# A change to a kernel

A Trainium2 kernel in raw Bass. Each change is traced through the code before it is run; then its result is given, and at the end why.

## The inputs

From the reference program:

~~~python
kernel_name = 'mk_xattn_ffn_d2_seqx_r4_f8dcd1'
~~~

The reference program's inputs, by name, type and shape:

~~~text
x: float32 [64, 128, 256]
ctx_1024: float32 [64, 128, 256]
L0_xattn_Wq: float32 [256, 1024]
L0_xattn_Wkv: float32 [256, 2048]
L0_xattn_Wo: float32 [1024, 256]
L0_xattn_ln1_w: float32 [256]
L0_xattn_ln1_b: float32 [256]
L0_xattn_ln2_w: float32 [256]
L0_xattn_ln2_b: float32 [256]
L0_ffn_router_w: float32 [16, 256]
L0_ffn_correction_bias: float32 [16]
L0_ffn_gate_w: float32 [16, 256, 64]
L0_ffn_up_w: float32 [16, 256, 64]
L0_ffn_down_w: float32 [16, 64, 256]
L0_ffn_shared_gate_w: float32 [512, 256]
L0_ffn_shared_up_w: float32 [512, 256]
L0_ffn_shared_down_w: float32 [256, 512]
L1_ffn_w1: float32 [1024, 256]
L1_ffn_conv_w: float32 [1024, 1, 3]
L1_ffn_conv_b: float32 [1024]
L1_ffn_w2: float32 [256, 1024]
~~~

## The kernel

This version passes the check below. Parts that the changes do not touch are left out, as marked.

~~~python
from contextlib import ExitStack
import numpy as np
from concourse import mybir
F32 = mybir.dt.float32
F32R = mybir.dt.float32r
BF16 = mybir.dt.bfloat16
F16 = mybir.dt.float16
ALU = mybir.AluOpType
ACT = mybir.ActivationFunctionType
AX = mybir.AxisListType
P = 128
SEQS, TOK, DIM = 64, 128, 256
KD = DIM // P
# ... lines 14 to 16 left out
ROUTED = EXPERTS * HID
GROUPS, PICK_GROUPS, PICK = 4, 2, 4
CONV_HID = 1024
# ... lines 20 to 22 left out
GB = 4
NG = SEQS // GB
class Stage:
# ... lines 26 to 31 left out
    def sems(self, *names):
        return [self.sem(n) for n in names]
    def sb(self, n, shape, dt=F32):
        return self.ctx.enter_context(self.nc.sbuf_tensor(f"{self.name}_{n}", shape, dt))
    def bank(self, n, dt=F32):
        return self.ctx.enter_context(
            self.nc.psum_tensor(f"{self.name}_{n}", [P, 2048 // mybir.dt.size(dt)], dt))
# ... lines 39 to 47 left out
def attention(nc, dve_step, pool_step, x_all, ident, half, x, ctx, wq, wkv, wo, ln_cols):
# ... lines 49 to 56 left out
    STAGES, PER_STAGE = 4, INNER // DIM
    FREE_XC = (SEQS - STAGES * PER_STAGE) // XC
    MO = INNER // P
    with Stage(nc, "attention") as st:
# ... lines 61 to 63 left out
        cols = st.sb("ln_cols", [P, 4, KD])
        ctx_sb = st.sb("ctx", [P, 2, DIM])
        lat = st.sb("latents", [P, 2, DIM])
        raw = st.sb("raw_stats", [P, 4, 6])
# ... lines 68 to 88 left out
        ctx_loaded, cols_loaded = st.sems("ctx_loaded", "cols_loaded")
        const_made, w_split = st.sems("const_made", "weights_split")
        stats_made, rstd_made, normed = st.sems("stats_made", "rstd_made", "normed")
        turned_in, kv_scaled, kv_high, kv_split = st.sems("turned_in", "kv_scaled", "kv_high", "kv_split")
        q_made, q_high, q_split = st.sems("q_made", "q_high", "q_split")
        k_made, k_high, k_split = st.sems("k_made", "k_high", "k_split")
        v_made, v_copied = st.sems("v_made", "v_copied")
        scored, maxed, exped = st.sems("scored", "maxed", "exponentials_made")
        inverted, divided, divided_last = st.sems("sums_inverted", "divided", "divided_last_heads")
        p_turned, p_copied_a, p_copied_b = st.sems("probs_turned", "probs_copied_a", "probs_copied_b")
        weighed, att_high, att_split = st.sems("values_weighed", "att_high", "att_split")
        out_made, x_added = st.sems("out_made", "x_added")
# ... lines 101 to 109 left out
        def stage_of(n):
            first = SEQS - (n % STAGES + 1) * PER_STAGE
# ... lines 112 to 151 left out
        def sp_program(sp):
            load_x(sp, 0)
            sp.dma_start(cols[:, :, :], ln_cols).then_inc(cols_loaded, 16)
            def load_ctx(p):
                if p:
                    sp.wait_ge(turned_in, 2 * p)
                sp.dma_start(ctx_sb[:, :, :], ctx[2 * p:2 * p + 2].rearrange("b t d -> t b d")
                             ).then_inc(ctx_loaded, 16)
            def load_weight(n):
                if n >= STAGES:
                    sp.wait_ge(w_split, n - STAGES + 1)
                sp.dma_start(stage_of(n), staged[n][0]).then_inc(stage_loaded[n % STAGES], 16)
# ... lines 164 to 171 left out
            sp.wait_ge(w_split, WO)
# ... lines 173 to 176 left out
        def pe_program(pe):
# ... lines 178 to 182 left out
            def turn_inputs(b):
                p, e = divmod(b, 2)
                bank = take_proj("in", b)
# ... lines 186 to 204 left out
            def project_q(g):
                p, i = divmod(g, QUADS)
                bank = take_proj("q", g)
# ... lines 208 to 215 left out
            def project_k(c):
                g, m = divmod(c, 2)
                p, i = divmod(g, QUADS)
                bank = take_proj("k", c)
# ... lines 220 to 228 left out
            def project_v(c):
                pj, e, t = c // 4, c // 2 % 2, c % 2
                p, j = divmod(pj, 2)
                bank = take_proj("v", c)
# ... lines 233 to 236 left out
                three_pass(bank[:, :], kv_of(p, (t, e)), columns(wkv_p, w, w + OCT)).then_inc(v_made, 1)
# ... lines 238 to 279 left out
            def output(b):
                e = b % 2
                pe.wait_ge(att_split, b // 2 * PER_PAIR + 2 * (QUADS - 1) + e + 1)
                if not b:
                    pe.wait_ge(w_split, WO)
                bank = take_proj("out", b)
                n = 0
                for m in range(MO):
                    for l, r in ((attT_hi, 0), (attT_hi, 1), (attT_lo, 0)):
                        made = pe.matmul(bank[:, 0:DIM], l[:, e, m, :], wo_p[r][:, m, :],
                                         start=n == 0, stop=n == 3 * MO - 1)
                        n += 1
                made.then_inc(out_made, 1)
# ... lines 293 to 316 left out
        def act_program(act):
            def split_inputs(b):
# ... lines 319 to 325 left out
                for k in range(KD):
# ... lines 327 to 333 left out
                    act.activation(kv_hi[p % 2][:, k, :, e, :], kv_full[k][:, :, :], ACT.Copy).then_inc(kv_high, 1)
# ... lines 335 to 341 left out
            def high_k(c):
# ... lines 343 to 345 left out
                act.activation(k_hi[c % 3][:, :, :].rearrange("p e t -> p (e t)"), proj_of("k", c)[:, :],
                               ACT.Copy, scale=1.0).then_inc(k_high, 1)
# ... lines 348 to 364 left out
            def copy_probs(n):
# ... lines 366 to 368 left out
                act.copy(probT[:, 0:2].rearrange("p h t c -> p (h t c)"), turned[0][:, :]).then_inc(p_copied_a, 1)
            def high_heads(n):
# ... lines 371 to 374 left out
                act.activation(attT_hi[:, e, QT * i:QT * i + QT, :].rearrange("p m t -> p (m t)"),
                               heads_out[:, 0:QT * TOK], ACT.Copy).then_inc(att_high, 1)
# ... lines 377 to 398 left out
        def dve_program(dve):
# ... lines 400 to 414 left out
            def norm_a(p):
                xs, cs, ls = pair(p)
                if 2 * p % XC == 0:
                    dve.wait_ge(x_loaded[2 * p // XC], 16)
                dve.wait_ge(ctx_loaded, 16 * (p + 1))
                stats(xs + cs, mv[0])
            def norm_b(p):
                xs, cs, ls = pair(p)
# ... lines 423 to 427 left out
            def norm_c(p):
                xs, cs, ls = pair(p)
# ... lines 430 to 456 left out
            def divide(n):
                dve.wait_ge(exped, n + 1)
                dve.reciprocal(inv[:, n % 2, :], sums[:, n % 2, :]).then_inc(inverted, 1)
# ... lines 460 to 474 left out
            def add_out(b):
                dve.wait_ge(out_made, b + 1)
                dve.tensor_tensor(x_all[:, b, :], x_all[:, b, :], proj_of("out", b)[:, 0:DIM], ALU.add
                                  ).then_inc(x_added, 1)
# ... lines 479 to 507 left out
        def pool_program(pool):
# ... lines 509 to 513 left out
            def inverse_std(p, i, n):
                pool.wait_ge(stats_made, 2 * p + i + 1)
                pool_step(pool, pool.tensor_scalar(var_eps[i][:, 0:n], mv[i][:, 0:n, 1], EPS, None, ALU.add))
                pool.tensor_tensor(rstd[i][:, 0:n], var_eps[i][:, 0:n], half[:, 0:n], ALU.pow
                                   ).then_inc(rstd_made, 1)
# ... lines 519 to 548 left out
def experts(nc, dve_step, pool_step, x_all, ident, half, router, bias, gate, up, down, s_gate, s_up, s_down):
    TILES = ROUTED // P
    STILES = SHARED // P
    STAGES = 3
    with Stage(nc, "experts") as st:
# ... lines 554 to 560 left out
        raw = st.sb("raw_stats", [P, GB, 6])
# ... lines 562 to 572 left out
        silu = [st.sb(f"silu{i}", [P, GB * TOK]) for i in range(2)]
# ... lines 574 to 595 left out
        out_ps = [st.bank(f"out{i}") for i in range(2)]
        small_loaded = st.sem("small_loaded")
        stage_loaded = [st.sem(f"stage_loaded{i}") for i in range(STAGES)]
        below_made, select_made, w_split = st.sems("below_made", "select_made", "weights_split")
        stats_made, rstd_made = st.sems("stats_made", "rstd_made")
        normed, turned, xT_copied, xT_high, xT_split = st.sems("normed", "turned", "xT_copied", "xT_high", "xT_split")
        logits_made, tanh_made, routed = st.sems("logits_made", "tanh_made", "routed")
        comb_turned, comb_ready = st.sems("combine_turned", "combine_ready")
        gate_made, silu_made, spread_made, up_made = st.sems("gate_made", "silu_made", "spread_made", "up_made")
        silu_weighed, hid_weighed, hid_high, hid_split = st.sems("silu_weighed", "hidden_weighed", "hidden_high",
                                                                 "hidden_split")
        down_made, out_added = st.sems("down_made", "out_added")
# ... lines 608 to 631 left out
        def sp_program(sp):
            sp.dma_start(router_w[:, :, :], router.rearrange("(k p) n -> p k n", p=P)).then_inc(small_loaded, 16)
            sp.dma_start(bias_w[:, :], bias).then_inc(small_loaded, 16)
            for n, (src, buf, hi, lo) in enumerate(staged):
                if n >= STAGES:
                    sp.wait_ge(w_split, n - STAGES + 1)
                sp.dma_start(buf, src).then_inc(stage_loaded[n % STAGES], 16)
        def pe_program(pe):
            def turn(g, k):
                pe.wait_ge(normed, g + 1)
                if k:
                    pe.wait_ge(xT_copied, 2 * g + 1)
                elif g:
                    pe.wait_ge(comb_ready, g)
                for i in range(GB):
                    made = pe.transpose(misc[:, i * P:(i + 1) * P], xn[:, i, k * P:(k + 1) * P], ident[:, :])
                made.then_inc(turned, 1)
# ... lines 649 to 726 left out
        def act_program(act):
            def copy_x(g, k):
# ... lines 729 to 734 left out
                act.copy(xT[:, k, :], misc[:, :]).then_inc(xT_copied, 1)
            def high_x(g):
# ... lines 737 to 740 left out
                act.activation(xT_hi[s][:, :, :], xT[:, :, :], ACT.Copy).then_inc(xT_high, 1)
# ... lines 742 to 747 left out
            def copy_weights(g):
                act.wait_ge(comb_turned, g + 1)
                if g >= 2:
                    act.wait_ge(spread_made, TILES * (g - 1))
                act.activation(combT[g % 2][:, :], misc[0:2 * EXPERTS, :], ACT.Copy).then_inc(comb_ready, 1)
            def gate_silu(n):
# ... lines 754 to 757 left out
                act.activation(silu[s][:, :], g_ps[s][:, :], ACT.Silu).then_inc(silu_made, 1)
            def high_hidden(n):
# ... lines 760 to 762 left out
                act.activation(hid_hi[n % 3][:, :], weighed[n % 2], ACT.Copy).then_inc(hid_high, 1)
# ... lines 764 to 780 left out
        def dve_program(dve):
# ... lines 782 to 862 left out
            def weigh_hidden(n):
                s = n % 2
                dve.wait_ge(silu_made, n + 1)
                if is_routed(n):
                    dve.wait_ge(spread_made, spreads(n) + 1)
                    tt(silu[s][:, :], silu[s][:, :], c_ps[:, :], ALU.mult).then_inc(silu_weighed, 1)
# ... lines 869 to 872 left out
                tt(weighed[s], silu[s][:, :], u_ps[s][:, :], ALU.mult).then_inc(hid_weighed, 1)
            def add_out(g):
                dve.wait_ge(down_made, per * (g + 1))
                for i in range(2):
                    xs = x_all[:, GB * g + 2 * i:GB * g + 2 * i + 2, :].rearrange("p b d -> p (b d)")
# ... lines 878 to 895 left out
        def pool_program(pool):
# ... lines 897 to 907 left out
            def inverse_std(g):
                pool.wait_ge(stats_made, g + 1)
                pool_step(pool, pool.tensor_scalar(var_eps[:, :], mv[:, :, 1], EPS, None, ALU.add))
                pool.tensor_tensor(rstd[:, :], var_eps[:, :], half[:, :], ALU.pow).then_inc(rstd_made, 1)
# ... lines 912 to 936 left out
def distances(nc, dve_step, pool_step, x_all, ident, half, ctx, ctxT, dist):
    with Stage(nc, "distance") as st:
        ctx_sb = [st.sb(f"ctx{i}", [P, GB, DIM]) for i in range(3)]
# ... lines 940 to 943 left out
        raw = st.sb("raw_stats", [P, GB, 6])
# ... lines 945 to 954 left out
        loaded = [st.sem(f"ctx_loaded{i}") for i in range(3)]
        stored = [st.sem(f"dist_stored{i}") for i in range(2)]
        ones_made, stats_made, rstd_made, normed = st.sems("ones_made", "stats_made", "rstd_made", "normed")
        x_turned, x_copied, x_squared, ctx_squared = st.sems("x_turned", "x_copied", "x_squared", "ctx_squared")
        multiplied, clamped, rooted = st.sems("multiplied", "clamped", "rooted")
        def sp_program(sp):
            def fetch(g):
                s = g % 3
                if g >= 3:
                    sp.wait_ge(multiplied, g - 2)
                    sp.wait_ge(ctx_squared, GB * (g - 2))
# ... lines 966 to 972 left out
            for g in range(NG + 1):
                if g:
                    sp.wait_ge(rooted, g)
# ... lines 976 to 979 left out
            for s in range(2):
                sp.wait_ge(stored[s], 16 * (NG // 2))
        def pe_program(pe):
            def turn(g):
                pe.wait_ge(normed, g + 1)
                for k in range(KD):
                    if g:
                        pe.wait_ge(x_squared, 2 * g - 1 + k)
                    for i in range(GB):
                        made = pe.transpose(turned[k][:, i * P:(i + 1) * P], xn[g % 2][:, i, k * P:(k + 1) * P],
                                            ident[:, :])
                    made.then_inc(x_turned, 1)
            def multiply(g):
# ... lines 993 to 999 left out
                for i in range(GB):
                    cols = slice(i * TOK, (i + 1) * TOK)
# ... lines 1002 to 1039 left out
        def dve_program(dve):
# ... lines 1041 to 1057 left out
            def copy_x(g):
                s = g % 2
                for k in range(KD):
# ... lines 1061 to 1063 left out
                    dve.tensor_scalar(xT[s][:, k, :], turned[k][:, :], -2.0, None, ALU.mult).then_inc(x_copied, 1)
# ... lines 1065 to 1099 left out
def align(nc, dve_step, pool_step, dist, entries):
# ... lines 1101 to 1106 left out
    with Stage(nc, "align") as st:
# ... lines 1108 to 1116 left out
        edges_set, row_made, gathered = st.sems("edges_set", "row_made", "entries_gathered")
# ... lines 1118 to 1131 left out
        def dve_program(dve):
# ... lines 1133 to 1154 left out
            for i in range(N):
# ... lines 1156 to 1163 left out
                dve.tensor_tensor_scan(cost[lanes[h], k + 1, 1:], out, cost[lanes[h], k + 1, 1:], BIG, ALU.min,
                                       ALU.add).then_inc(row_made, 1)
# ... lines 1166 to 1169 left out
            for i in reversed(range(N)):
                h, k = i % 2, i // 2
                dve_step(dve, dve.scalar_tensor_tensor(junk[lanes[h], 1:], columns[lanes[h], 0, 1:],
                                                       path[lanes[h], i + 1:i + 2], rise[lanes[h], k, 1:], ALU.is_le,
                                                       ALU.mult, accum_out=path[lanes[1 - h], i:i + 1]))
# ... lines 1175 to 1181 left out
def conv_ffn(nc, dve_step, pool_step, x_all, ident, half, ctx, entries, w1T, w2T, conv_w, conv_b, out):
    TILES = CONV_HID // P
    NT = NG * TILES
    with Stage(nc, "conv") as st:
        w1q = st.sb("w1_ternary", [P, KD, CONV_HID], F32R)
        w2q = st.sb("w2_ternary", [P, TILES, DIM], BF16)
        w_sb = st.sb("w_stage", [P, 2, KD * CONV_HID])
        absum = st.sb("abs_sum", [P, 2])
        w_mean = st.sb("w_mean", [P, 2])
        w_inv = st.sb("w_inv", [P, 2])
        ones = st.sb("ones", [P, P])
        cw = st.sb("conv_w", [P, TILES, 3])
        cb = st.sb("conv_b", [P, TILES])
        ctx_sb = [st.sb(f"ctx{i}", [P, GB, DIM]) for i in range(2)]
# ... lines 1196 to 1200 left out
        path_sb = [st.sb(f"path{i}", [P, GB, TOK]) for i in range(2)]
        raw = st.sb("raw_stats", [P, GB, 6])
# ... lines 1203 to 1206 left out
        shift = st.sb("shift", [P, GB])
        xn = st.sb("xn", [P, GB, DIM])
        amax = st.sb("x_absmax", [P, GB])
        inv1 = st.sb("x_inv", [P, GB])
        q1 = st.sb("x_scale", [P, GB])
        x_unit = st.sb("x_unit", [P, GB])
# ... lines 1213 to 1231 stand in the diff
        ones_made, ramp_made, bounds_made, bounds_copied = st.sems("ones_made", "ramp_made", "bounds_made",
                                                                   "bounds_copied")
        w_summed, w_total, mean_made, w_inverted, w_scaled, w_ternary = st.sems(
            "weights_summed", "weights_total", "mean_made", "weights_inverted", "weights_scaled", "weights_ternary")
        middles_made, gap_made, path_made, expanded, x_added = st.sems("middles_made", "gap_made", "path_made",
                                                                       "expanded", "x_added")
        stats_made, rstd_made = st.sems("stats_made", "rstd_made")
        normed, units_made, scaled_up, whole, quantised = st.sems("normed", "x_units_made", "x_scaled_up", "x_whole",
                                                                  "x_quantised")
# ... lines 1241 to 1254 stand in the diff
            sp.dma_start(w_sb[:, 1, :].rearrange("p (m n) -> p m n", m=TILES), w2T.rearrange("(m p) n -> p m n", p=P)
                         ).then_inc(w_loaded, 16)
            sp.dma_start(cw[:, :, :], conv_w).then_inc(w_loaded, 16)
# ... lines 1258 to 1264 stand in the diff
                sp.wait_ge(finished, 2 * g + 2)
                sp.dma_start(out[GB * g:GB * g + GB].rearrange("b t d -> t b d"), x_out[g % 2][:, :, :]
                             ).then_inc(stored[g % 2], 16)
            load_ctx(0)
# ... lines 1269 to 1278 stand in the diff
            def weight_total():
                pe.wait_ge(w_summed, 1)
                pe.wait_ge(ones_made, 1)
                pe.matmul(b_ps[:, 0:2], ones[:, :], absum[:, :], start=True, stop=True).then_inc(w_total, 1)
            def turn_entries():
                for n in range(2):
# ... lines 1285 to 1310 stand in the diff
            def hidden(n):
                g, m = divmod(n, TILES)
                s = g % 2
                ps = h_ps[n % 3]
                if not m:
                    pe.wait_ge(x_ready, 2 * g + 2)
                if not n:
# ... lines 1318 to 1384 stand in the diff
                    act.wait_ge(ones_made, 1)
                    act.wait_ge(middles_made, 1)
                if g >= 2:
                    act.wait_ge(path_made, g - 1)
                for i in range(GB):
# ... lines 1390 to 1403 stand in the diff
                act.wait_ge(rstd_made, g + 1)
                if g:
                    act.wait_ge(x_turned, 2 * g)
                for i in range(GB):
                    made = act.activation(xn[:, i, :], x_all[:, GB * g + i, :], ACT.Identity, scale=rstd[:, i:i + 1],
                                          bias=shift[:, i:i + 1])
                made.then_inc(normed, 1)
            def scale_weights():
                act.wait_ge(w_inverted, 1)
                for n in range(2):
                    act.activation(w_sb[:, n, :], w_sb[:, n, :], ACT.Copy, scale=w_inv[:, n:n + 1], bias=ROUND
                                   ).then_inc(w_scaled, 1)
            def scale_up(g):
                act.wait_ge(units_made, g + 1)
                for i in range(GB):
                    made = act.activation(xn[:, i, :], xn[:, i, :], ACT.Copy, scale=q1[:, i:i + 1], bias=ROUND)
                made.then_inc(scaled_up, 1)
            def scale_down(g):
                act.wait_ge(whole, g + 1)
                for i in range(GB):
                    made = act.activation(xn[:, i, :], xn[:, i, :], ACT.Copy, scale=x_unit[:, i:i + 1])
                made.then_inc(quantised, 1)
            def leading_part(g, k):
                s = g % 2
                act.wait_ge(x_turned, 2 * g + k + 1)
                if g >= 2:
                    act.wait_ge(h_made, TILES * (g - 1))
                act.activation(xT_hi[s][:, k, :], t_ps[:, :], ACT.Copy).then_inc(turned_high, 1)
            def middle(n):
                m, r = n % TILES, n % 3
                act.wait_ge(h_made, n + 1)
                if n >= 3:
                    act.wait_ge(silu_done, n - 2)
# ... lines 1437 to 1443 stand in the diff
                                   scale=cw[:, m, 2:3]).then_inc(side_made, 1)
# ... lines 1445 to 1459 stand in the diff
                if g >= 2:
# ... lines 1461 to 1499 stand in the diff
                for n in range(2):
                    made = dve.tensor_reduce(absum[:, n:n + 1], w_sb[:, n, :], AX.X, ALU.add,
                                             apply_absolute_value=True)
                made.then_inc(w_summed, 1)
                dve.wait_ge(w_total, 1)
                dve.tensor_scalar(w_mean[:, :], b_ps[:, 0:2], 1.0 / (DIM * CONV_HID), 1e-5, ALU.mult, ALU.max
                                  ).then_inc(mean_made, 1)
                dve.wait_ge(mean_made, 1)
                dve.reciprocal(w_inv[:, :], w_mean[:, :]).then_inc(w_inverted, 1)
            def weight_ternary(n, dst):
                w = w_sb[:, n, :]
                dve.wait_ge(w_scaled, n + 1)
                dve_step(dve, dve.tensor_scalar(w, w, ROUND, 1.0, ALU.subtract, ALU.min))
                dve.tensor_scalar(dst, w, -1.0, None, ALU.max).then_inc(w_ternary, 1)
            def middles():
                dve.wait_ge(bounds_copied, 1)
                dve_step(dve, dve.tensor_tensor(off_middle[:, :], bounds[:, 0, :], bounds[:, 1, :], ALU.add))
# ... lines 1517 to 1533 stand in the diff
            def quant_c(g):
                dve.wait_ge(normed, g + 1)
                dve_step(dve, dve.tensor_reduce(amax[:, :], xn[:, :, :], AX.X, ALU.max, apply_absolute_value=True))
                dve_step(dve, dve.tensor_scalar(inv1[:, :], amax[:, :], 1e-5, 1.0 / 127.0, ALU.max, ALU.mult))
                dve.reciprocal(q1[:, :], inv1[:, :])
                dve.tensor_scalar(x_unit[:, :], inv1[:, :], w_mean[:, 0:1], None, ALU.mult).then_inc(units_made, 1)
# ... lines 1540 to 1542 left out
            def trailing_part(g, k):
                s = g % 2
                dve.wait_ge(turned_high, 2 * g + k + 1)
                dve.tensor_tensor(xT_lo[s][:, k, :], t_ps[:, :], xT_hi[s][:, k, :].bitcast(F32), ALU.subtract
                                  ).then_inc(x_ready, 1)
            def taps(n):
# ... lines 1549 to 1618 stand in the diff
                      allow_small_or_imprecise_dtypes=True).then_inc(ramp_made, 1)
            def inverse_std(g):
                pool.wait_ge(stats_made, g + 1)
                if g:
                    pool.wait_ge(normed, g)
                pool.tensor_scalar(neg_mean[:, :], mv[:, :, 0], -1.0, None, ALU.mult)
                pool_step(pool, pool.tensor_scalar(var_eps[:, :], mv[:, :, 1], EPS, None, ALU.add))
                pool_step(pool, pool.tensor_tensor(rstd[:, :], var_eps[:, :], half[:, :], ALU.pow))
                pool.tensor_tensor(shift[:, :], neg_mean[:, :], rstd[:, :], ALU.mult).then_inc(rstd_made, 1)
# ... lines 1628 to 1639 stand in the diff
                pool.wait_ge(out_weighed, 2 * g + half_ + 1)
                pool.tensor_tensor(x_out[s][:, rows, :], x_out[s][:, rows, :],
# ... lines 1642 to 1657 stand in the diff
            block.scalar(act_program)
            block.vector(dve_program)
            block.gpsimd(pool_program)
def build(nc, x, ctx, ctxT, wq, wkv, wo, ln_cols, router, bias, gate, up, down, s_gate, s_up, s_down,
          w1T, w2T, conv_w, conv_b, out):
    dist = nc.dram_tensor("dist", (SEQS, TOK, TOK), F32, kind="Internal").ap()
    dve_step, pool_step = Steps(nc, "dve_step"), Steps(nc, "pool_step")
    with nc.sbuf_tensor("x_all", [P, SEQS, DIM], F32) as x_all, \
            nc.sbuf_tensor("ident", [P, P], F32) as ident, nc.sbuf_tensor("minus_half", [P, 4], F32) as half:
        attention(nc, dve_step, pool_step, x_all, ident, half, x, ctx, wq, wkv, wo, ln_cols)
        experts(nc, dve_step, pool_step, x_all, ident, half, router, bias, gate, up, down, s_gate, s_up, s_down)
        distances(nc, dve_step, pool_step, x_all, ident, half, ctx, ctxT, dist)
        with nc.sbuf_tensor("path_entries", [SEQS, TOK + 1], F32) as entries:
            align(nc, dve_step, pool_step, dist, entries)
            conv_ffn(nc, dve_step, pool_step, x_all, ident, half, ctx, entries, w1T, w2T, conv_w, conv_b, out)
def kernel(**inputs):
# ... lines 1674 to 1677 left out
    arrays = {
# ... lines 1679 to 1688 left out
        "gate": a["L0_ffn_gate_w"].transpose(1, 0, 2).reshape(DIM, ROUTED),
        "up": a["L0_ffn_up_w"].transpose(1, 0, 2).reshape(DIM, ROUTED),
        "down": a["L0_ffn_down_w"].reshape(ROUTED, DIM),
# ... lines 1692 to 1707 left out
~~~

## The check

Each version is built for the chip and then run in the instruction-level simulator with its race detector on. The run must end, and the outputs must be finite and agree with the reference within bounds. A version can fail by a data race, a semaphore race, a deadlock, NaN or inf, wrong values, a read of memory that it has not written, or a refusal by the build. The simulator fills memory that was never written with NaN and refuses most reads of bytes that still belong to an earlier tile.

## Change 1, to the kernel above

~~~diff
--- before.py
+++ after.py
@@ -1213,19 +1213,20 @@
         xT_hi, xT_lo = ([st.sb(f"xT_{n}{i}", [P, KD, GB * TOK], F32R) for i in range(2)] for n in ("hi", "lo"))
         acc = [st.sb(f"acc{i}", [P, GB, TOK]) for i in range(3)]
         side = [st.sb(f"side{i}", [P, GB, TOK]) for i in range(2)]
-        act_h = [st.sb(f"act_h{i}", [P, TILES, GB * TOK + 16])[:, :, 0:GB * TOK] for i in range(2)]
-        hmax = st.sb("h_absmax_part", [P, GB * TOK])
+        act_h = [st.sb(f"act_h{i}", [P, TILES, GB * TOK]) for i in range(2)]
+        hmax = st.sb("h_absmax_part", [P, GB, TILES])
         amax2 = st.sb("h_absmax", [P, GB])
         inv2 = [st.sb(f"h_inv{i}", [P, GB]) for i in range(2)]
         q2 = st.sb("h_scale", [P, GB])
-        q2_b = st.sb("h_scale_b", [P, GB * TOK])
+        q2_b = [st.sb(f"h_scale_b{i}", [P, GB * TOK]) for i in range(2)]
         hq = [st.sb(f"hq{i}", [P, TILES, GB * TOK], BF16) for i in range(2)]
         x_out = [st.sb(f"x_out{i}", [P, GB, DIM]) for i in range(2)]
         ex_ps = st.bank("expand")
         t_ps = st.bank("turned")
         b_ps = st.bank("broadcast")
         h_ps = [st.bank(f"h_ps{i}") for i in range(3)]
-        o_ps = [st.bank(f"out_ps{i}") for i in range(2)]
+        o_ps = st.bank("out_ps")
+        hT_ps = st.bank("hidden_turned")
         w_loaded = st.sem("weights_loaded")
         ctx_loaded = [st.sem(f"ctx_loaded{i}") for i in range(2)]
         stored = [st.sem(f"out_stored{i}") for i in range(2)]
@@ -1241,14 +1242,20 @@
         x_turned, turned_high, x_ready = st.sems("x_turned", "turned_high", "x_ready")
         h_made, mid_made, conv_done, silu_done = st.sems("hidden_made", "middle_made", "conv_done", "silu_done")
         side_made, side_added = st.sems("side_made", "side_added")
-        h_maxed, max_turned, q2_made, q2_turned, q2_copied = st.sems("hidden_maxed", "max_turned", "q2_made",
-                                                                     "q2_turned", "q2_copied")
+        h_turned, h_maxed, q2_made, q2_turned, q2_copied = st.sems("hidden_turned", "hidden_maxed", "q2_made",
+                                                                   "q2_turned", "q2_copied")
         h_scaled, hq_ready = st.sems("h_scaled", "hq_ready")
         out_made, out_weighed, finished = st.sems("out_made", "out_weighed", "finished")
         def quant_tile_in(n):
             t = n - TILES - 5
             return divmod(t, TILES) if 0 <= t < NT else None
-        STEPS = range((NG + 2) * TILES)
+        def live(g):
+            return 0 <= g < NG
+        def on_dve(g, m):
+            return g == NG - 1 and m % 2 == 1
+        def pool_scaled(g, m):
+            return TILES * g + (m // 2 + 1 if g == NG - 1 else m + 1)
+        STEPS = range((NG + 2) * TILES + 4)
         def sp_program(sp):
             sp.dma_start(w_sb[:, 0, :].rearrange("p (k n) -> p k n", k=KD), w1T.rearrange("(k p) n -> p k n", p=P)
                          ).then_inc(w_loaded, 16)
@@ -1258,7 +1265,7 @@
             sp.dma_start(cb[:, :], conv_b).then_inc(w_loaded, 16)
             def load_ctx(g):
                 if g >= 2:
-                    sp.wait_ge(expanded, g - 1)
+                    sp.wait_ge(expanded, 2 * (g - 1))
                 sp.dma_start(ctx_sb[g % 2][:, :, :], ctx[GB * g:GB * g + GB].rearrange("b t d -> t b d")
                              ).then_inc(ctx_loaded[g % 2], 16)
             def store(g):
@@ -1269,10 +1276,10 @@
             load_ctx(1)
             for n in STEPS:
                 g, m = divmod(n, TILES)
-                if 2 <= g and m == 7:
-                    store(g - 2)
-                if g + 2 < NG and m == 3:
+                if m == 0 and 2 <= g + 2 < NG:
                     load_ctx(g + 2)
+                if m == 3 and live(g - 3):
+                    store(g - 3)
             for s in range(2):
                 sp.wait_ge(stored[s], 16 * (NG // 2))
         def pe_program(pe):
@@ -1285,26 +1292,24 @@
                     made = pe.transpose(ex_ps[:, n * SEQS:(n + 1) * SEQS], entries[:, 1 - n:1 - n + TOK],
                                         ident[0:SEQS, 0:SEQS])
                 made.then_inc(bounds_made, 1)
-            def expand(g):
-                s = g % 2
-                pe.wait_ge(ctx_loaded[s], 16 * (g // 2 + 1))
-                pe.wait_ge(path_made, g + 1)
-                if g:
-                    pe.wait_ge(x_added, g)
-                    pe.wait_ge(x_ready, 2 * g)
+            def expand(g, half_):
+                s = g % 2
+                if not half_:
+                    pe.wait_ge(ctx_loaded[s], 16 * (g // 2 + 1))
+                    pe.wait_ge(path_made, g + 1)
+                if g or half_:
+                    pe.wait_ge(x_added, 2 * g + half_)
                 else:
                     pe.wait_ge(bounds_copied, 1)
-                for bank, first in ((ex_ps, 0), (t_ps, 2)):
-                    for i in range(2):
-                        made = pe.matmul(bank[:, i * DIM:(i + 1) * DIM], path_sb[s][:, first + i, :],
-                                         ctx_sb[s][:, first + i, :], start=True, stop=True)
+                for i in range(2):
+                    b = 2 * half_ + i
+                    made = pe.matmul(ex_ps[:, i * DIM:(i + 1) * DIM], path_sb[s][:, b, :], ctx_sb[s][:, b, :],
+                                     start=True, stop=True)
                 made.then_inc(expanded, 1)
             def turn(g, k):
                 pe.wait_ge(quantised, g + 1)
-                if k:
-                    pe.wait_ge(x_ready, 2 * g + 1)
-                else:
-                    pe.wait_ge(x_added, g + 1)
+                if g or k:
+                    pe.wait_ge(x_ready, 2 * g + k)
                 for i in range(GB):
                     made = pe.transpose(t_ps[:, i * P:(i + 1) * P], xn[:, i, k * P:(k + 1) * P], ident[:, :])
                 made.then_inc(x_turned, 1)
@@ -1318,67 +1323,75 @@
                     pe.wait_ge(w_ternary, 1)
                 if n >= 3:
                     pe.wait_ge(conv_done, n - 2)
+                    if (n - 3) % 2:
+                        pe.wait_ge(side_made, (n - 3) // 2 + 1)
                 for k in range(KD):
                     for part in (xT_hi, xT_lo):
                         made = pe.matmul(ps[:, :], w1q[:, k, m * P:(m + 1) * P], part[s][:, k, :],
                                          start=k == 0 and part is xT_hi, stop=k == KD - 1 and part is xT_lo)
                 made.then_inc(h_made, 1)
-            def turn_max(g):
-                pe.wait_ge(h_maxed, 2 * g + 2)
+            def turn_hidden(n):
+                g, m = divmod(n, TILES)
+                pe.wait_ge(silu_done, n + 1)
+                if n:
+                    pe.wait_ge(h_maxed, n)
+                for i in range(GB):
+                    made = pe.transpose(hT_ps[:, i * P:(i + 1) * P], act_h[g % 2][:, m, i * TOK:(i + 1) * TOK],
+                                        ident[:, :])
+                made.then_inc(h_turned, 1)
+            def spread_scale(g):
+                pe.wait_ge(q2_made, g + 1)
                 if g:
                     pe.wait_ge(q2_copied, g)
                 else:
                     pe.wait_ge(mean_made, 1)
                 for i in range(GB):
-                    made = pe.transpose(b_ps[:, i * TOK:(i + 1) * TOK], hmax[:, i * TOK:(i + 1) * TOK], ident[:, :])
-                made.then_inc(max_turned, 1)
-            def spread_scale(g):
-                pe.wait_ge(q2_made, g + 1)
-                for i in range(GB):
                     made = pe.transpose(b_ps[:, i * TOK:(i + 1) * TOK], q2[:, i:i + 1].broadcast_to([P, P]),
                                         ident[:, :])
                 made.then_inc(q2_turned, 1)
             def output(g, half_):
-                bank = o_ps[half_]
                 pe.wait_ge(hq_ready, TILES * (g + 1))
                 q = hq[g % 2]
-                if not g:
+                if not g and not half_:
                     pe.wait_ge(w_ternary, 2)
                 else:
-                    pe.wait_ge(out_weighed, 2 * g)
+                    pe.wait_ge(out_weighed, 2 * g + half_)
                 for i in range(2):
                     for m in range(TILES):
-                        made = pe.matmul(bank[:, i * DIM:(i + 1) * DIM],
+                        made = pe.matmul(o_ps[:, i * DIM:(i + 1) * DIM],
                                          q[:, m, (2 * half_ + i) * TOK:(2 * half_ + i + 1) * TOK], w2q[:, m, :],
                                          start=m == 0, stop=m == TILES - 1)
                 made.then_inc(out_made, 1)
             turn_entries()
-            expand(0)
+            expand(0, 0)
+            expand(0, 1)
             weight_total()
             for k in range(KD):
                 turn(0, k)
-            expand(1)
+            expand(1, 0)
+            expand(1, 1)
             for n in STEPS:
                 g, m = divmod(n, TILES)
                 if n < NT:
                     hidden(n)
-                if 2 <= g and m in (6, 7):
-                    output(g - 2, m - 6)
-                if 1 <= g <= NG:
-                    if m == 3:
-                        turn_max(g - 1)
-                    if m == 4:
-                        spread_scale(g - 1)
-                if g + 1 < NG and m in (5, 6):
-                    turn(g + 1, m - 5)
-                if g + 2 < NG and m == 7:
-                    expand(g + 2)
+                if m in (4, 6) and live(g + 1):
+                    turn(g + 1, (m - 4) // 2)
+                if 0 <= n - 4 < NT:
+                    turn_hidden(n - 4)
+                if m == 4 and live(g - 1):
+                    spread_scale(g - 1)
+                if m in (4, 6) and live(g + 2):
+                    expand(g + 2, (m - 4) // 2)
+                if m == 6 and live(g - 2):
+                    output(g - 2, 0)
+                if m == 0 and live(g - 3):
+                    output(g - 3, 1)
         def act_program(act):
             def copy_bounds():
                 act.wait_ge(bounds_made, 1)
                 act.copy(bounds[:, :, :], ex_ps[:, 0:2 * SEQS].rearrange("p (a b) -> p a b", a=2)
                          ).then_inc(bounds_copied, 1)
-            def paths(g):
+            def path_distance(g):
                 s = g % 2
                 if not g:
                     act.wait_ge(ramp_made, 1)
@@ -1390,14 +1403,18 @@
                     made = act.activation(gap[s][:, i, :], column[:, :], ACT.Abs,
                                           bias=off_middle[:, GB * g + i:GB * g + i + 1])
                 made.then_inc(gap_made, 1)
+            def path_gap(g):
+                s = g % 2
                 act.wait_ge(gap_made, 2 * g + 1)
                 for i in range(GB):
                     made = act.activation(gap[s][:, i, :], gap[s][:, i, :], ACT.Relu,
                                           bias=neg_reach[:, GB * g + i:GB * g + i + 1])
                 made.then_inc(gap_made, 1)
+            def path_entry(g):
+                s = g % 2
                 act.wait_ge(gap_made, 2 * g + 2)
                 if g >= 2:
-                    act.wait_ge(expanded, g - 1)
+                    act.wait_ge(expanded, 2 * (g - 1))
                 act.activation(path_sb[s][:, :, :], gap[s][:, :, :], ACT.Relu, scale=-4.0, bias=ones[:, 0:1]
                                ).then_inc(path_made, 1)
             def normalise(g):
@@ -1437,7 +1454,6 @@
                 act.activation(acc[r][:, :, :], h_ps[r][:, :].rearrange("p (b t) -> p b t", b=GB), ACT.Identity,
                                scale=cw[:, m, 1:2], bias=cb[:, m:m + 1]).then_inc(mid_made, 1)
                 if n % 2:
-                    act.wait_ge(mid_made, n + 1)
                     if n >= 4:
                         act.wait_ge(side_added, n // 2 - 1)
                     act.activation(side[n // 2 % 2][:, :, :], h_ps[r][:, :].rearrange("p (b t) -> p b t", b=GB), ACT.Copy,
@@ -1445,15 +1461,17 @@
             def silu(n):
                 g, m = divmod(n, TILES)
                 act.wait_ge(conv_done, n + 1)
+                if n % 2:
+                    act.wait_ge(side_added, n // 2 + 1)
                 if g >= 2:
                     act.wait_ge(hq_ready, TILES * (g - 2) + m + 1)
                 act.activation(act_h[g % 2][:, m, :].rearrange("p (b t) -> p b t", b=GB), acc[n % 3][:, :, :],
                                ACT.Silu).then_inc(silu_done, 1)
             def copy_scale(g):
                 act.wait_ge(q2_turned, g + 1)
-                if g:
-                    act.wait_ge(h_scaled, TILES * g)
-                act.copy(q2_b[:, :], b_ps[:, :]).then_inc(q2_copied, 1)
+                if g >= 2:
+                    act.wait_ge(h_scaled, TILES * (g - 1))
+                act.copy(q2_b[g % 2][:, :], b_ps[:, :]).then_inc(q2_copied, 1)
             def weigh_out(g, half_):
                 s = g % 2
                 act.wait_ge(out_made, 2 * g + half_ + 1)
@@ -1461,39 +1479,51 @@
                     act.wait_ge(stored[s], 16 * (g // 2))
                 for i in range(2):
                     b = 2 * half_ + i
-                    made = act.activation(x_out[s][:, b, :], o_ps[half_][:, i * DIM:(i + 1) * DIM], ACT.Copy,
+                    made = act.activation(x_out[s][:, b, :], o_ps[:, i * DIM:(i + 1) * DIM], ACT.Copy,
                                           scale=inv2[s][:, b:b + 1])
                 made.then_inc(out_weighed, 1)
             copy_bounds()
-            paths(0)
-            paths(1)
+            for g in range(2):
+                path_distance(g)
+                path_gap(g)
+                path_entry(g)
             normalise(0)
             scale_weights()
             scale_up(0)
             scale_down(0)
             for k in range(KD):
                 leading_part(0, k)
+            path_distance(2)
+            path_gap(2)
+            path_entry(2)
             for n in STEPS:
                 g, m = divmod(n, TILES)
-                if g + 1 < NG and m in (6, 7):
-                    leading_part(g + 1, m - 6)
-                if 3 <= n <= NT + 2:
-                    silu(n - 3)
                 if 1 <= n <= NT:
                     middle(n - 1)
-                if 2 <= g and m in (6, 7):
-                    weigh_out(g - 2, m - 6)
-                if 1 <= g <= NG and m == 4:
-                    copy_scale(g - 1)
-                if g + 1 < NG:
-                    if m == 1:
+                if 0 <= n - 3 < NT:
+                    silu(n - 3)
+                if live(g + 1):
+                    if m == 0:
                         normalise(g + 1)
                     if m == 2:
                         scale_up(g + 1)
+                    if m == 3:
+                        scale_down(g + 1)
+                    if m in (5, 7):
+                        leading_part(g + 1, (m - 5) // 2)
+                if live(g + 3):
+                    if m == 1:
+                        path_distance(g + 3)
                     if m == 4:
-                        scale_down(g + 1)
-                if g + 2 < NG and m == 3:
-                    paths(g + 2)
+                        path_gap(g + 3)
+                    if m == 7:
+                        path_entry(g + 3)
+                if m == 4 and live(g - 1):
+                    copy_scale(g - 1)
+                if m == 7 and live(g - 2):
+                    weigh_out(g - 2, 0)
+                if m == 1 and live(g - 3):
+                    weigh_out(g - 3, 1)
         def dve_program(dve):
             def weight_means():
                 dve.wait_ge(w_loaded, 64)
@@ -1517,17 +1547,16 @@
                 dve.tensor_tensor(neg_reach[:, :], bounds[:, 1, :], bounds[:, 0, :], ALU.subtract)
                 dve_step(dve, dve.tensor_scalar(off_middle[:, :], off_middle[:, :], -0.5, None, ALU.mult))
                 dve.tensor_scalar(neg_reach[:, :], neg_reach[:, :], 0.5, None, ALU.mult).then_inc(middles_made, 1)
-            def add_expanded(g):
-                dve.wait_ge(expanded, g + 1)
-                for bank, first in ((ex_ps, 0), (t_ps, 2)):
-                    xs = x_all[:, GB * g + first:GB * g + first + 2, :].rearrange("p b d -> p (b d)")
-                    made = dve.tensor_tensor(xs, xs, bank[:, :], ALU.add)
-                made.then_inc(x_added, 1)
-            def quant_a(g):
-                dve.wait_ge(x_added, g + 1)
-                for i in range(GB):
-                    made = dve.bn_stats(raw[:, i, :], x_all[:, GB * g + i, :])
+            def add_expanded(g, half_):
+                first = GB * g + 2 * half_
+                xs = x_all[:, first:first + 2, :].rearrange("p b d -> p (b d)")
+                dve.wait_ge(expanded, 2 * g + half_ + 1)
+                dve.tensor_tensor(xs, xs, ex_ps[:, :], ALU.add).then_inc(x_added, 1)
+                dve.wait_ge(x_added, 2 * g + half_ + 1)
+                for i in range(2):
+                    made = dve.bn_stats(raw[:, 2 * half_ + i, :], x_all[:, first + i, :])
                 dve_step(dve, made)
+            def moments(g):
                 for i in range(GB):
                     made = dve.bn_aggr(mv[:, i, :], raw[:, i, :])
                 made.then_inc(stats_made, 1)
@@ -1549,70 +1578,75 @@
                 m, r = n % TILES, n % 3
                 h = h_ps[r][:, :].rearrange("p (b t) -> p b t", b=GB)
                 dve.wait_ge(mid_made, n + 1)
-                if n % 2:
-                    dve.wait_ge(side_added, n // 2 + 1)
-                else:
+                if not n % 2:
                     dve_step(dve, dve.scalar_tensor_tensor(acc[r][:, :, 0:TOK - 1], h[:, :, 1:], cw[:, m, 2:3],
                                                            acc[r][:, :, 0:TOK - 1], ALU.mult, ALU.add))
                 dve.scalar_tensor_tensor(acc[r][:, :, 1:], h[:, :, 0:TOK - 1], cw[:, m, 0:1], acc[r][:, :, 1:],
                                          ALU.mult, ALU.add).then_inc(conv_done, 1)
-            def hidden_max(g, part):
-                cols = slice(part * 2 * TOK, (part + 1) * 2 * TOK)
-                dve.wait_ge(silu_done, TILES * (g + 1))
-                if g:
-                    dve.wait_ge(max_turned, g)
-                dve.tensor_reduce(hmax[:, cols], act_h[g % 2][:, :, cols].rearrange("p m t -> p t m"), AX.X, ALU.max,
+            def hidden_max(n):
+                dve.wait_ge(h_turned, n + 1)
+                dve.tensor_reduce(hmax[:, :, n % TILES], hT_ps[:, :].rearrange("p (b c) -> p b c", b=GB), AX.X, ALU.max,
                                   apply_absolute_value=True).then_inc(h_maxed, 1)
             def hidden_scale(g):
                 s = g % 2
-                dve.wait_ge(max_turned, g + 1)
-                dve_step(dve, dve.tensor_reduce(amax2[:, :], b_ps[:, :].rearrange("p (b t) -> p b t", b=GB), AX.X,
-                                                ALU.max))
+                dve.wait_ge(h_maxed, TILES * (g + 1))
+                dve_step(dve, dve.tensor_reduce(amax2[:, :], hmax[:, :, :], AX.X, ALU.max))
                 dve_step(dve, dve.tensor_scalar(amax2[:, :], amax2[:, :], 1e-5, 1.0 / 127.0, ALU.max, ALU.mult))
                 if g:
                     dve.wait_ge(q2_turned, g)
+                dve.reciprocal(q2[:, :], amax2[:, :]).then_inc(q2_made, 1)
                 if g >= 2:
                     dve.wait_ge(out_weighed, 2 * (g - 1))
-                dve.tensor_scalar(inv2[s][:, :], amax2[:, :], w_mean[:, 1:2], None, ALU.mult)
-                dve.reciprocal(q2[:, :], amax2[:, :]).then_inc(q2_made, 1)
-                dve.wait_ge(q2_made, g + 1)
+                dve_step(dve, dve.tensor_scalar(inv2[s][:, :], amax2[:, :], w_mean[:, 1:2], None, ALU.mult))
+            def scale_tile(g, m):
+                t = act_h[g % 2][:, m, :]
+                dve.wait_ge(q2_turned, g + 1)
+                dve_step(dve, dve.tensor_tensor(t, t, b_ps[:, :], ALU.mult))
             def quant_tile(g, m):
-                dve.wait_ge(h_scaled, TILES * g + m + 1)
+                if on_dve(g, m):
+                    scale_tile(g, m)
+                else:
+                    dve.wait_ge(h_scaled, pool_scaled(g, m))
                 if g >= 2:
                     dve.wait_ge(out_made, 2 * (g - 1))
                 dve.tensor_scalar(hq[g % 2][:, m, :], act_h[g % 2][:, m, :], ROUND, ROUND, ALU.add, ALU.subtract
                                   ).then_inc(hq_ready, 1)
             middles()
             weight_means()
-            add_expanded(0)
-            quant_a(0)
+            for half_ in range(2):
+                add_expanded(0, half_)
+            moments(0)
             weight_ternary(0, w1q[:, :, :].rearrange("p k n -> p (k n)"))
             quant_c(0)
             quant_d(0)
             weight_ternary(1, w2q[:, :, :].rearrange("p m n -> p (m n)"))
             for k in range(KD):
                 trailing_part(0, k)
+            for half_ in range(2):
+                add_expanded(1, half_)
+            moments(1)
             for n in STEPS:
                 g, m = divmod(n, TILES)
-                if 2 <= n <= NT + 1:
+                if 0 <= n - 2 < NT:
                     taps(n - 2)
-                if g + 1 < NG and m in (6, 7):
-                    trailing_part(g + 1, m - 6)
+                if 0 <= n - 4 < NT:
+                    hidden_max(n - 4)
+                if m == 3 and live(g - 1):
+                    hidden_scale(g - 1)
                 if quant_tile_in(n - 1) is not None:
                     quant_tile(*quant_tile_in(n - 1))
-                if 1 <= g <= NG:
-                    if m in (2, 3):
-                        hidden_max(g - 1, m - 2)
-                    if m == 4:
-                        hidden_scale(g - 1)
-                if g + 1 < NG:
-                    if m == 0:
-                        add_expanded(g + 1)
-                        quant_a(g + 1)
-                    if m == 2:
+                if live(g + 1):
+                    if m == 1:
                         quant_c(g + 1)
-                    if m == 4:
+                    if m == 3:
                         quant_d(g + 1)
+                    if m in (5, 7):
+                        trailing_part(g + 1, (m - 5) // 2)
+                if live(g + 2):
+                    if m in (5, 7):
+                        add_expanded(g + 2, (m - 5) // 2)
+                    if m == 7:
+                        moments(g + 2)
         def pool_program(pool):
             pool.memset(ones[:, :], 1.0).then_inc(ones_made, 1)
             pool.iota(column[:, :], pattern=[[1, TOK]], base=0, channel_multiplier=0,
@@ -1628,12 +1662,13 @@
             def add_side(n):
                 r = n % 3
                 pool.wait_ge(side_made, n // 2 + 1)
+                pool.wait_ge(conv_done, n + 1)
                 pool.tensor_tensor(acc[r][:, :, 0:TOK - 1], acc[r][:, :, 0:TOK - 1], side[n // 2 % 2][:, :, 1:],
                                    ALU.add).then_inc(side_added, 1)
             def scale_tile(g, m):
                 t = act_h[g % 2][:, m, :]
                 pool.wait_ge(q2_copied, g + 1)
-                pool.tensor_tensor(t, t, q2_b[:, :], ALU.mult).then_inc(h_scaled, 1)
+                pool.tensor_tensor(t, t, q2_b[g % 2][:, :], ALU.mult).then_inc(h_scaled, 1)
             def finish(g, half_):
                 s = g % 2
                 rows = slice(2 * half_, 2 * half_ + 2)
@@ -1642,16 +1677,19 @@
                                    x_all[:, GB * g + 2 * half_:GB * g + 2 * half_ + 2, :], ALU.add
                                    ).then_inc(finished, 1)
             inverse_std(0)
+            inverse_std(1)
             for n in STEPS:
                 g, m = divmod(n, TILES)
-                if 1 <= n <= NT and n % 2 == 0:
-                    add_side(n - 1)
-                if quant_tile_in(n) is not None:
+                if 0 <= n - 2 < NT and n % 2:
+                    add_side(n - 2)
+                if quant_tile_in(n) is not None and not on_dve(*quant_tile_in(n)):
                     scale_tile(*quant_tile_in(n))
-                if g + 1 < NG and m == 0:
-                    inverse_std(g + 1)
-                if 2 <= g and m in (6, 7):
-                    finish(g - 2, m - 6)
+                if m == 0 and live(g - 3):
+                    finish(g - 3, 0)
+                if m == 2 and live(g - 3):
+                    finish(g - 3, 1)
+                if m == 7 and live(g + 2):
+                    inverse_std(g + 2)
         with nc.Block() as block:
             block.sync(sp_program)
             block.tensor(pe_program)
~~~

### Trace

1. The hunks, in order.
- Buffers: `act_h` loses its padding. `hmax` becomes [P, GB, TILES] and `q2_b` becomes a pair. `o_ps` becomes one bank and `hT_ps` is new.
- Semaphores: `h_turned` replaces `max_turned`. `live`, `on_dve` and `pool_scaled` are new, and `STEPS` grows by 4.
- SP: `expanded` counts halves, and loads and stores move.
- PE: `expand` is split by half and leaves `t_ps`. `turn` loses its `x_added` wait. `hidden` gains a `side_made` wait. `turn_hidden` is new, and `output` shares one bank.
- ACT: paths are split in three. The `mid_made` wait before `side` goes. `silu` waits on `side_added` for odd tiles, and the schedule moves.
- DVE: `add_expanded` works by half and `moments` is split off. Odd `taps` drops its `side_added` wait. `hidden_max` works per tile, and `scale_tile` takes odd tiles of the last group.
- Pool: `add_side` waits on `conv_done`, and steps move.

2. Space. `act_h` gives back 2·8·16·4 = 1024 bytes per partition, `hmax` goes from 2048 to 128, and `q2_b` adds 2048. The sum falls by 896. Banks: ex, t, b, three h, o and hT make 8, as 3 + 3 + 2 did.

3. Is `ex_ps` safe across halves? `expand(g, half_)` waits `x_added` 2g+half_, and `add_expanded` increments once per half after `expanded` 2g+half_+1. For g=2: waits 4 and 5, made by DVE for (1,1) and (2,0). At (0,0), `bounds_copied` covers the turned entries. `path_entry(3)` waits `expanded` 4, which is both halves of groups 0 and 1. `load_ctx(2)` waits 2. Both counts fit two buffers.

4. Is `t_ps` safe without `x_added`? `expand` no longer writes it. `turn(g,k)` waits `x_ready` 2g+k, which follows the ACT read (through `turned_high`) and the DVE read. Nothing else uses that bank.

5. `mv` and `raw` are single buffers: can `moments(g+2)` overwrite `mv` before Pool has read group g+1? `quant_c(g+1)` at m=1 waits `normed` g+2, which follows `rstd_made` g+2; `moments(g+2)` comes at m=7 on the same queue. For `moments(1)`, `quant_c(0)` comes first. `inverse_std(1)` waits `normed` 1 before it rewrites `rstd` and `shift`. Ordered.

6. The new maximum. `turn_hidden(n)` waits `silu_done` n+1 and `h_maxed` n. Four fp32 128×128 transposes fill 2 KiB of `hT_ps`. The reduction writes `hmax[:, :, n % TILES]`, GB values of token × batch. At step 8g+3, `hidden_max` handles tile 8g−1, then `hidden_scale(g-1)` waits `h_maxed` 8g and reduces over the 8 tiles. The result [P, GB] has the old layout, token on the partition. All 8 columns are written first. Pool overwrites `act_h` only after `q2_copied`, which follows all `h_turned`, so the PE reads are over.

7. Scales. `q2` waits `q2_turned` g. `inv2[s]` waits `out_weighed` 2(g−1) and is followed by `dve_step`, so it is complete before any `hq_ready` of that group, which `out_made` follows. `q2_b[g % 2]` waits `h_scaled` 8(g−1): group g−2 has been scaled. In the last group Pool scales m=0,2,4,6, and `pool_scaled` gives 121 to 124, matching its increments.

8. Does DVE's `scale_tile` read `b_ps` beside ACT's `copy_scale(15)`? Its own wait is only `q2_turned`. But `quant_tile(15,0)`, earlier on DVE, waits `h_scaled` 121, and Pool made that after `q2_copied` 16. The copy is complete. The operation has one PSUM input, legal on VectorE.

9. `o_ps`: `output(g, half_)` waits `out_weighed` 2g+half_, the previous reader. `hq` reuse waits `out_made` 2(g−1). `output(15,1)` falls at n=136+8=144, `weigh_out` at 145, `finish` at 146 and `store` at 147. `STEPS` ends at 147, so all are issued.

10. Deadlock? At step n, `middle(n-1)` needs PE step n−1. `taps(n-2)` needs ACT n−1. `silu(n-3)` needs DVE n−1 and Pool n−1. `turn_hidden(n-4)` needs ACT n−1. `hidden_max(n-4)` needs PE n. At m=4, PE's `turn` needs ACT m=3, which needs DVE's `quant_d` at m=3, which needs ACT m=2. `spread_scale` needs DVE m=3, and `copy_scale` then needs PE m=4. Middle trip g=8: `inverse_std(10)` needs `stats_made` 11 from DVE at m=7, which needs PE m=6. No circle appears.

11. The odd tiles. Data first: n=1 uses `acc[1]`. `taps(1)` writes columns 1 to 127 and increments `conv_done` to 2. Pool waits that, adds `side` into columns 0 to 126, and `silu(1)` waits `side_added` 1. `hidden(4)` writes `h_ps[1]` after `conv_done` 2 and `side_made` (1)//2+1 = 1. Data and bank rewrite are ordered.

12. Who reads `h_ps[1]` meanwhile? ACT issues the middle activation with `.then_inc(mid_made, 1)`, then for odd n at once `act.activation(side[n // 2 % 2][:, :, :], h_ps[r]...)`. For n=1 it has no wait between, since `n >= 4` is false. DVE's `taps(1)` does `dve.wait_ge(mid_made, n + 1)` and then reads `h[:, :, 0:TOK - 1]` of the same bank. Both become ready when the middle activation completes.

13. Is there a line that orders them? The removed `dve.wait_ge(side_added, n // 2 + 1)` did, since Pool's add followed `side_made`. The replacements sit on PE (`side_made`), Pool (`conv_done`) and ACT's later `silu`; none stands before DVE's tap. In a middle trip, n=61, `side` waits `side_added` 29, tile 57's add, which is long past. At n=127 it is the same. DVE has no wait on `side_made` anywhere in the printed lines of this stage.

14. Does it matter that both only read? The Trainium skill's PSUM page says ScalarE and VectorE on one bank and quadrant at once raise `PSUM_COLLISION`, a pair of reads included, and that colliding readers mostly get wrong data. All 128 partitions of one bank are read here, so all four quadrants meet. The values are not in a write race, so a detector that looks only at writes would stay silent.

15. Weighing. Slots, counts, last trips and the maximum's layout hold. The one unordered pair is ACT's `side` read against DVE's odd tap in `h_ps[r]`, on every odd tile from n=1, and overlap is the expected timing. The forecast is a PSUM bank conflict, with the doubt that the checker may let two reads pass.

Verdict before the run: it fails with a data race (chance of passing: 39 in 100).

### Result

The version deadlocked.

~~~text
DeadlockException: Deadlock detected!
simulate(): machine quiescent with 34 timeline(s) still parked — deadlock:
  core 0 I-43066: parked on SemWait { wait: SyncWait { sync_type: semaphore, id: 217, ant_name: Some("conv_expanded"), wait_mode: sem_ge_imm, wait_value: Some(2), wait_reg: None }, receive_overhead_ns: 0 }
  core 0 I-43137: parked on SemWait { wait: SyncWait { sync_type: semaphore, id: 218, ant_name: Some("conv_x_added"), wait_mode: sem_ge_imm, wait_value: Some(1), wait_reg: None }, receive_overhead_ns: 29 }
  core 0 I-45638: parked on SemWait { wait: SyncWait { sync_type: semaphore, id: 220, ant_name: Some("conv_rstd_made"), wait_mode: sem_ge_imm, wait_value: Some(1), wait_reg: None }, receive_overhead_ns: 8 }
[cut]
~~~

## Trying a fix

The printed part names three waits. `conv_expanded` at 2 fits SP's `load_ctx(2)`, `conv_x_added` at 1 fits PE's `expand(0, 1)`, and `conv_rstd_made` at 1 fits ACT's `normalise(0)`; the rest is cut. PE issues `expand(0, 1)` before `weight_total()`. DVE runs `weight_means()`, which waits `w_total` 1, before `add_expanded(0, 0)` makes `x_added` 1. Each queue therefore waits for the other. The new startup line `expand(0, 1)` ahead of `weight_total()` closed the circle. The repair must issue `weight_total()` before that wait; its `b_ps` and inputs are independent of the halves. `expand(1, 1)` has no such circle. Separately, steps 12 to 14 hold: odd `taps` needs a `side_made` wait, since that bank conflict would stand behind the deadlock.

~~~diff
--- before.py
+++ after.py
@@ -1365,6 +1365,6 @@
             turn_entries()
             expand(0, 0)
+            weight_total()
             expand(0, 1)
-            weight_total()
             for k in range(KD):
                 turn(0, k)
@@ -1579,5 +1579,7 @@
                 h = h_ps[r][:, :].rearrange("p (b t) -> p b t", b=GB)
                 dve.wait_ge(mid_made, n + 1)
-                if not n % 2:
+                if n % 2:
+                    dve.wait_ge(side_made, n // 2 + 1)
+                else:
                     dve_step(dve, dve.scalar_tensor_tensor(acc[r][:, :, 0:TOK - 1], h[:, :, 1:], cw[:, m, 2:3],
                                                            acc[r][:, :, 0:TOK - 1], ALU.mult, ALU.add))
~~~

After the patch, `weight_total()` needs only `w_summed` and `ones_made`, so DVE leaves `weight_means()`, makes `x_added` 1 and releases `expand(0, 1)`. The `side_made` wait counts one increment per odd tile, made by ACT a step earlier; `side` itself waits only for an older tile's `side_added`, so no new circle arises. No space is added. The remaining risk is a data race in the moved steps or left-out lines. Chance of passing: 85 in 100.

The patched version passed the check.

The run confirms that the deadlock is gone; the patched version was not run on a chip. Moving `weight_total()` cures the cycle and takes back no line of the change's plan; putting it before `expand(0, 0)` would serve too. The repair need not be on PE, as "must" above has it: calling `add_expanded(0, 0)` before `weight_means()` on DVE would open the circle as well (not run). The `side_made` wait gives up the overlap of ACT's `side` read with DVE's odd tap. No run tested either hunk alone, so whether the check would have reported that pair is not shown.

## Why change 1 failed

The rule comes from the code: each queue runs in order, so a wait cannot be met when its increment lies behind another queue's wait for something issued after the first.

Before the change, `expand(0)` filled two banks and waited for `bounds_copied`, with no `x_added` wait, so PE reached `weight_total()` without DVE's addition.

A chip would hang too, since the Trainium skill's hang page lists an unsatisfiable set of semaphore waits as a cause (not run).

The trace in hindsight. Step 10 went wrong. It asked "Deadlock?" but traced the steps of the main loop alone, ending "No circle appears"; no step laid the calls before the loop side by side. Step 3 had the decisive wait, "`expand(g, half_)` waits `x_added` 2g+half_", but ran g=2 and (0,0), skipping (0,1). It did not ask whether DVE could reach `add_expanded(0, 0)` by then. The printed order of calls on the two queues was enough to answer that.

The suspicion of steps 12 to 14 stands in the code of the failing version: both engines read `h_ps[r]` for odd tiles with nothing ordering them, and the skill's PSUM page counts reads against reads as a collision. The deadlock stopped that version first, and the patched version already has `dve.wait_ge(side_made, n // 2 + 1)`, so no run got through the loop with the unordered pair. Step 15 ranked this fault first without noticing that the calls before the loop are reached before it.

To carry over. When a change adds a wait for another queue's work, run both queues by hand from their first call, the calls before the loop included, and check that the other queue does not, before it makes the increment, wait for something issued after the new wait.
